# A change to a kernel

A Trainium2 kernel in Tile for eight cores. Each change is traced through the code before it is run; then its result is given, and at the end why.

## The inputs

From the reference program:

~~~python
kernel_name = 'mk_adaln_d1_jaxref_r4_8f7cc7'
_drawn_inputs = setup_float32
def setup_float32(seed: int=0):
    np.random.seed(seed)
    _w = jnp.asarray
    def _L0_attn_setup():
        import jax, jax.numpy as jnp
        import numpy as np
        import math
        DIM = 256
        H = 16
        DK = DIM // H
        SEG = 128
        NN = 2
        DIL = 4
        B, L = (2, 2048)
        def _attn(q, k, v):
            scores = jnp.einsum('bshqd,bshkd->bshqk', q, k) / math.sqrt(q.shape[-1])
            a = jax.nn.softmax(scores, axis=-1)
            return jnp.einsum('bshqk,bshkd->bshqd', a, v)
        key = jax.random.key(0)
        ks = jax.random.split(key, 9)
        scale = 1.0 / math.sqrt(DIM)
        def lin(k):
            return jax.random.normal(k, (DIM, DIM), jnp.float32) * scale
        return {'x': jax.random.normal(ks[0], (B, L, DIM), jnp.float32), 'Wq': lin(ks[1]), 'bq': jnp.zeros((DIM,), jnp.float32), 'Wk': lin(ks[2]), 'bk': jnp.zeros((DIM,), jnp.float32), 'Wv': lin(ks[3]), 'bv': jnp.zeros((DIM,), jnp.float32), 'Wo': lin(ks[4]), 'bo': jnp.zeros((DIM,), jnp.float32)}
    _L0_attn_in = _L0_attn_setup()
    def _L0_ffn_setup():
        import jax, jax.numpy as jnp
        import numpy as np
        B, N, D, E, R, K = (4, 512, 256, 8, 64, 2)
        key = jax.random.key(0)
        ks = jax.random.split(key, 5)
        scale = 0.02
        return {'x': jax.random.normal(ks[0], (B, N, D), dtype=jnp.float32), 'gate_w': jax.random.normal(ks[1], (D, E), dtype=jnp.float32) * scale, 'Wu': jax.random.normal(ks[2], (E, D, R), dtype=jnp.float32) * scale, 'Wv': jax.random.normal(ks[3], (E, D, R), dtype=jnp.float32) * scale, 'Wo': jax.random.normal(ks[4], (E, R, D), dtype=jnp.float32) * scale}
    _L0_ffn_in = _L0_ffn_setup()
    _L0_c = _w((lambda *s: np.random.randn(*s).astype(np.float32) * 0.05)(8, 256))
    _L0_wmod = _w((lambda *s: np.random.randn(*s).astype(np.float32) * 0.05)(256, 6 * 256) * 256 ** (-0.5))
    _d = {'L0_attn_x': _L0_attn_in['x'], 'L0_attn_Wq': _L0_attn_in['Wq'], 'L0_attn_bq': _L0_attn_in['bq'], 'L0_attn_Wk': _L0_attn_in['Wk'], 'L0_attn_bk': _L0_attn_in['bk'], 'L0_attn_Wv': _L0_attn_in['Wv'], 'L0_attn_bv': _L0_attn_in['bv'], 'L0_attn_Wo': _L0_attn_in['Wo'], 'L0_attn_bo': _L0_attn_in['bo'], 'L0_ffn_gate_w': _L0_ffn_in['gate_w'], 'L0_ffn_Wu': _L0_ffn_in['Wu'], 'L0_ffn_Wv': _L0_ffn_in['Wv'], 'L0_ffn_Wo': _L0_ffn_in['Wo'], 'L0_c': _L0_c, 'L0_wmod': _L0_wmod}
    _x0 = _d['L0_attn_x']
    _d['L0_attn_x'] = jax.random.normal(jax.random.fold_in(jax.random.key(0), 1), (8, 2048, 256), dtype=_x0.dtype)
    del _x0
    return _d
def setup_float32(seed=0):
    import zlib
    import numpy as np
    out = dict(_drawn_inputs(seed))
    spreads = {'L0_attn_bq': (0.0, 0.8),
     'L0_attn_bk': (0.0, 0.8),
     'L0_attn_bv': (0.0, 0.1),
     'L0_attn_bo': (0.0, 0.332)}
    factors = {'L0_ffn_gate_w': 8.0, 'L0_ffn_Wu': 8.0, 'L0_ffn_Wv': 8.0, 'L0_ffn_Wo': 8.0}
    for name, (base, spread) in spreads.items():
        noise = np.random.default_rng([zlib.crc32(name.encode()), seed]).standard_normal(out[name].shape)
        drawn = base * np.exp(spread * noise) if base else spread * noise
        out[name] = jnp.asarray(drawn.astype(out[name].dtype))
    for name, factor in factors.items():
        out[name] = (out[name] * factor).astype(out[name].dtype)
    return out
def setup_inputs():
    return {k: jnp.asarray(v).astype(jnp.bfloat16) for k, v in setup_float32(0).items()}
~~~

## The kernel

This version passes the check below.

~~~python
import ml_dtypes
import numpy as np
import concourse.bass as bass
from concourse import mybir
from concourse.libnrt import (
    PhysicalAddress,
    get_dma_mask_from_physical,
    logical_to_physical_core_id,
)
BF = mybir.dt.bfloat16
F32 = mybir.dt.float32
U32 = mybir.dt.uint32
ACT = mybir.ActivationFunctionType
ALU = mybir.AluOpType
AX = mybir.AxisListType
ENG = mybir.EngineType
ALL = ("core_a", "core_b", "hbm")
NSEG, NH, DK = 16, 16, 16
OFFS = (-2, 1, -1, 2)
EPS = 1e-5
CHUNKS = ((0, 4), (4, 4), (8, 4), (12, 1), (13, 3))
BATCH = {39: (0, 1), 57: (2, 3)}
X2B = 3
def input_shard_spec():
    return {
        "L0_attn_x": (ALL, None, None),
        "L0_c": (ALL, None),
    }
def kernel(tc, ins, outs):
    nc = tc.nc
    out = outs[0]
    x_d = ins["L0_attn_x"]
    V, S, G, T = nc.vector, nc.scalar, nc.gpsimd, nc.tensor
    bf = ml_dtypes.bfloat16
    sel_np = np.zeros((8, 4, 128), np.float32)
    for m in range(4):
        for e in range(2):
            sel_np[2 * m + e, m, 64 * e:64 * e + 64] = 1.0
    cst_np = np.zeros((128, 12), np.float32)
    p = np.arange(128)
    cst_np[:, 0] = (p // 16) % 2 == 0
    cst_np[:, 1] = (p // 16) % 2 == 1
    cst_np[:, 2] = EPS
    cst_np[:, 4:12] = np.arange(8)[None, :]
    idn = np.concatenate([np.eye(128), 0.25 * np.eye(128)], axis=1)
    ident_d = nc.inline_tensor(idn.astype(bf), "ident")
    sel_d = nc.inline_tensor(sel_np.astype(bf), "sel")
    cst_d = nc.inline_tensor(cst_np, "cst")
    import contextlib
    with contextlib.ExitStack() as ex:
        cp = ex.enter_context(tc.sbuf_pool(name="const", bufs=1))
        wk = ex.enter_context(tc.sbuf_pool(name="work", bufs=2))
        psS = ex.enter_context(tc.psum_pool(name="psS", bufs=4))
        psO = ex.enter_context(tc.psum_pool(name="psO", bufs=2))
        psM = ex.enter_context(tc.psum_pool(name="psM", bufs=2))
        rp = ex.enter_context(tc.tile_pool(name="rp", bufs=1, space=bass.MemoryType.DRAM))
        dr = ex.enter_context(tc.tile_pool(name="dr", bufs=2, space=bass.MemoryType.DRAM))
        def const(shape, dt, name):
            return cp.tile(shape, dt, name=name)
        x_sb = const([128, NSEG, 256], BF, "x_sb")
        c_col = const([128, 2], BF, "c_col")
        wmod = const([128, 2, 1536], BF, "wmod")
        wq = const([128, 2, 256], BF, "wq")
        wkk = const([128, 2, 256], BF, "wkk")
        wv = const([128, 2, 256], BF, "wv")
        wo = const([128, 2, 256], BF, "wo")
        bcols = const([128, 4, 2], BF, "bcols")
        bo_b = const([128, 256], BF, "bo_b")
        gw = const([128, 2, 8], BF, "gw")
        wu = const([128, 2, 8, 64], BF, "wu")
        wvf = const([128, 2, 8, 64], BF, "wvf")
        wof = const([128, 4, 256], BF, "wof")
        cst = const([128, 12], F32, "cst")
        idt = const([128, 2, 128], BF, "idt")
        sel = const([8, 4, 128], BF, "sel")
        ident, ident4 = idt[:, 0], idt[:, 1]
        mE, mO, epsc = cst[:, 0:1], cst[:, 1:2], cst[:, 2:3]
        iota8 = cst[:, 4:12]
        bq, bk, bv, bo_c = (bcols[:, i] for i in range(4))
        wz = const([128, 256], BF, "wz")
        G.memset(wz[:], 0.0)
        pwz = psM.tile([128, 512], F32, name="pwz", tag="m")
        for _ in range(18):
            T.matmul(pwz[:, 0:256], wz[:, 0:128], wz[:], start=True, stop=True)
        D = nc.sync.dma_start
        wmod_d = ins["L0_wmod"].rearrange("(k p) n -> p k n", p=128)
        def load_x(g):
            D(x_sb[:, g * 4:(g + 1) * 4, :],
              x_d[0, g * 512:(g + 1) * 512, :].rearrange("(t p) c -> p t c", p=128))
        def load_w(t, n):
            D(t[:], ins["L0_attn_" + n].rearrange("(k p) n -> p k n", p=128))
        S.dma_start(c_col[:], ins["L0_c"][0, :].rearrange("(k p) -> p k", p=128))
        S.dma_start(cst[:], cst_d[:])
        load_x(0)
        S.dma_start(wmod[:, :, 0:512], wmod_d[:, :, 0:512])
        D(idt[:], ident_d[:].rearrange("p (i q) -> p i q", i=2))
        S.preload_act_table_set("natural_log_exp_and_others")
        load_w(wkk, "Wk")
        for i, n in enumerate(("bq", "bk")):
            S.dma_start(bcols[:, i], ins["L0_attn_" + n].rearrange("(k p) -> p k", p=128))
        load_w(wq, "Wq")
        load_w(wv, "Wv")
        load_x(1)
        D(wmod[:, :, 512:1024], wmod_d[:, :, 512:1024])
        load_w(wo, "Wo")
        D(wmod[:, :, 1024:1536], wmod_d[:, :, 1024:1536])
        for i, n in enumerate(("bv", "bo")):
            D(bcols[:, 2 + i], ins["L0_attn_" + n].rearrange("(k p) -> p k", p=128))
        D(bo_b[:], ins["L0_attn_bo"][:].partition_broadcast(128))
        D(gw[:], ins["L0_ffn_gate_w"].rearrange("(k p) n -> p k n", p=128))
        D(wof[:], ins["L0_ffn_Wo"].rearrange("(m e) r n -> (e r) m n", e=2))
        load_x(2)
        load_x(3)
        for k in range(2):
            D(wu[:, k], ins["L0_ffn_Wu"][:, k * 128:(k + 1) * 128, :].rearrange("e p r -> p e r"))
            D(wvf[:, k], ins["L0_ffn_Wv"][:, k * 128:(k + 1) * 128, :].rearrange("e p r -> p e r"))
        D(sel[:], sel_d[:])
        kT = const([128, 2, 2048], BF, "kT")
        kd = const([128, 2, 19, 2, 32], BF, "kd")
        qEO = const([128, 2, NSEG, 2, 128], BF, "qEO")
        v_sb = const([128, NSEG, NH, 17], BF, "v_sb")
        VD = const([128, NSEG, 4, NH * 17], BF, "VD")
        xT = const([128, NSEG, 2, 128], BF, "xT")
        VDh = VD.rearrange("p s g (h d) -> p s g h d", d=17)
        V.memset(kd[:, :, 0:3, 0], 0.0)
        V.memset(kd[:, :, 16:19, 1], 0.0)
        V.memset(v_sb[:, :, :, 16:17], 1.0)
        def zero_vd(eng, segs):
            for s in segs:
                eng.memset(VD[:, s], 0.0)
                for s_, g in ((0, 0), (0, 2), (1, 0), (14, 3), (15, 1), (15, 3)):
                    if s_ == s:
                        eng.memset(VDh[32 * g:32 * g + 32, s, g, :, 16:17], 1.0)
        zero_vd(V, range(6))
        ec = const([128, 2], F32, "ec")
        rc = const([128, 2], F32, "rc")
        scf = const([128, 2], F32, "scf")
        schl = const([128, 2, 2], BF, "schl")
        schf = const([128, 2, 2], F32, "schf")
        mod = const([128, 12], F32, "mod")
        ca = const([128, 2], F32, "ca")
        cb = const([128, 2], F32, "cb")
        bqkf = const([128, 2, 2], F32, "bqkf")
        bqf, bkf = bqkf[:, 0], bqkf[:, 1]
        S.activation(ec[:], c_col[:], ACT.Exp, scale=-1.0)
        V.tensor_scalar(ec[:], ec[:], 1.0, None, ALU.add)
        V.reciprocal(rc[:], ec[:])
        V.tensor_tensor(scf[:], c_col[:], rc[:], ALU.mult)
        V.tensor_copy(schl[:, :, 0], scf[:])
        V.tensor_tensor(schl[:, :, 1], scf[:], schl[:, :, 0], ALU.subtract)
        def mod_cols(j0, j1):
            pm = psM.tile([128, 512], F32, name="pm", tag="m")
            for j in range(j0, j1):
                for k in range(2):
                    T.matmul(pm[:, 2 * (j - j0):2 * (j - j0) + 2], wmod[:, k, j * 128:(j + 1) * 128], schl[:, k],
                             start=k == 0, stop=k == 1)
            V.tensor_reduce(mod[:, j0:j1], pm[:, 0:2 * (j1 - j0)].rearrange("p (j i) -> p j i", i=2), AX.X, ALU.add)
        mod_cols(0, 4)
        sa, sb = mod[:, 0:2], mod[:, 6:8]
        V.tensor_scalar(ca[:], mod[:, 2:4], 1.0, None, ALU.add)
        def ln_scale(mv, n, name):
            ln = wk.tile([128, n], F32, name=name + "_ln")
            rs = wk.tile([128, n], F32, name=name + "_rs")
            nm = wk.tile([128, n], F32, name=name + "_nm")
            S.activation(ln[:], mv[:, :, 1], ACT.Ln, bias=epsc)
            S.activation(rs[:], ln[:], ACT.Exp, scale=-0.5)
            V.scalar_tensor_tensor(nm[:], mv[:, :, 0], -1.0, rs[:], ALU.mult, ALU.mult)
            return rs, nm
        def ln_apply(eng, src_of, n, mv, name):
            rs, nm = ln_scale(mv, n, name)
            xh = wk.tile([128, n, 256], BF, name=name + "_xh")
            for t in range(n):
                eng.tensor_scalar(xh[:, t], src_of(t), rs[:, t:t + 1], nm[:, t:t + 1], ALU.mult, ALU.add)
            return xh, rs
        def transpose_mod(xh, hT, ct, n, scale, bias, on_act=False):
            pt = psM.tile([128, n * 128], BF, name="pt", tag="m")
            for t in range(n):
                T.transpose(pt[:, t * 128:(t + 1) * 128], xh[:, t, ct * 128:(ct + 1) * 128], ident)
            if on_act:
                S.activation(hT[:, ct], pt[:], ACT.Identity, bias=bias[:, ct:ct + 1], scale=scale[:, ct:ct + 1])
            else:
                V.tensor_scalar(hT[:, ct], pt[:], scale[:, ct:ct + 1], bias[:, ct:ct + 1], ALU.mult, ALU.add)
        clk = dict(pe=0.0, act=0.0)
        def pe(cols):
            clk["pe"] += cols / 2.1
        def stats1(g):
            st = wk.tile([128, 4, 6], F32, name="st1")
            mv = wk.tile([128, 4, 2], F32, name="mv1")
            for t in range(4):
                V.bn_stats(st[:, t], x_sb[:, g * 4 + t])
                V.bn_aggr(mv[:, t], st[:, t])
            return mv
        def qkv(g):
            first = g == 0
            mv = stats1(g)
            if not first:
                zero_vd(G, range(4 * g + 2, min(4 * g + 6, NSEG)))
                yield 1500
            xh, _ = ln_apply(V if first else G, lambda t: x_sb[:, g * 4 + t], 4, mv, "l1")
            yield 4000
            hT = wk.tile([128, 2, 512], BF, name="l1_hT")
            for ct in range(2):
                transpose_mod(xh, hT, ct, 4, ca, sa, on_act=first and ct == 1)
                pe(512)
                if ct == 1:
                    done.add(("t", g))
                yield 300 + 1500 * ct
            if first:
                V.tensor_copy(bqkf[:], bcols[:, 0:2])
            def k_part(ct):
                cs = slice(ct * 128, ct * 128 + 128)
                pk = psM.tile([128, 512], F32, name="pk", tag="m")
                for k in range(2):
                    T.matmul(pk[:], wkk[:, k, cs], hT[:, k], start=k == 0, stop=k == 1)
                pe(1024)
                sl = slice(g * 512, (g + 1) * 512)
                if first:
                    S.activation(kT[:, ct, sl], pk[:], ACT.Identity, bias=bkf[:, ct:ct + 1])
                else:
                    V.tensor_scalar(kT[:, ct, sl], pk[:], bkf[:, ct:ct + 1], None, ALU.add)
                src = kT[:, ct, sl].rearrange("p (n t) -> p n t", t=128)[:, :, 0:128:4]
                eng = V if first else G
                eng.tensor_copy(kd[:, ct, g * 4:g * 4 + 4, 1], src)
                eng.tensor_copy(kd[:, ct, g * 4 + 3:g * 4 + 7, 0], src)
            def q_part(ct):
                cs = slice(ct * 128, ct * 128 + 128)
                pq = psM.tile([128, 512], F32, name="pq", tag="m")
                for k in range(2):
                    T.matmul(pq[:], wq[:, k, cs], hT[:, k], start=k == 0, stop=k == 1)
                pe(1024)
                qt = wk.tile([128, 4, 128], BF, name="qt")
                V.tensor_scalar(qt[:], pq.rearrange("p (n t) -> p n t", t=128), bqf[:, ct:ct + 1], None, ALU.add)
                eng = V
                eng.tensor_scalar(qEO[:, ct, g * 4:g * 4 + 4, 0], qt[:], mE, None, ALU.mult)
                eng.tensor_scalar(qEO[:, ct, g * 4:g * 4 + 4, 1], qt[:], mO, None, ALU.mult)
            def v_part(t2):
                pv = psM.tile([128, 2, 256], F32, name="pv", tag="m")
                for t in range(2):
                    tt = t2 * 2 + t
                    for k in range(2):
                        T.matmul(pv[:, t], hT[:, k, tt * 128:(tt + 1) * 128], wv[:, k], start=k == 0, stop=k == 1)
                pe(1024)
                s0 = g * 4 + t2 * 2
                S.activation(v_sb[:, s0:s0 + 2, :, 0:16], pv.rearrange("p t (h d) -> p t h d", d=16), ACT.Identity)
                clk["act"] += 478
            k_part(0)
            yield 300
            q_part(0)
            done.add(("half", g))
            yield 300
            if not first:
                k_part(1)
                yield 300
                q_part(1)
                yield 300
            for t2 in range(2):
                v_part(t2)
                yield 300
            for gi, off in enumerate(OFFS):
                n0 = max(g * 4, off)
                n1 = min(g * 4 + 4, NSEG + off)
                (S if first and gi % 2 else nc.sync).dma_start(VD[32 * gi:32 * gi + 32, n0 - off:n1 - off, gi, :],
                                                             v_sb[0:128:4, n0:n1].rearrange("p s h d -> p s (h d)"))
            done.add(("v", g))
            if first:
                yield 0
                k_part(1)
                yield 0
                q_part(1)
            done.add(g)
            yield 300
            for t2 in range(2):
                px = psM.tile([128, 2, 2, 128], BF, name="px", tag="m")
                for t in range(2):
                    for k in range(2):
                        T.transpose(px[:, t, k], x_sb[:, g * 4 + t2 * 2 + t, k * 128:(k + 1) * 128], ident)
                pe(512)
                s0 = g * 4 + t2 * 2
                S.activation(xT[:, s0:s0 + 2], px[:], ACT.Identity)
                clk["act"] += 478
                yield 300
        done = set()
        ones = const([128, 128], BF, "ones")
        onesf = const([128, 128], F32, "onesf")
        scb = const([128, 2, 2, 128], BF, "scb")
        bvb = const([128, 2, 128], BF, "bvb")
        bvf = const([128, 2, 2], F32, "bvf")
        gab = const([128, 512], F32, "gab")
        ga, gb = gab[:, 0:256], gab[:, 256:512]
        wo2 = const([128, 2, 272], BF, "wo2")
        wof2 = const([128, 4, 256], BF, "wof2")
        gbo = const([128, 256], F32, "gbo")
        brow = {nv: const([128, 256], F32, f"brow{nv}") for nv in (2, 3, 4)}
        gwf = const([128, 2, 8], F32, "gwf")
        G0 = const([128, 2, 8], F32, "G0")
        Gc = const([128, 2, 8], F32, "Gc")
        Gx = const([128, 2, 16], BF, "Gx")
        wo2T = const([128, 2, 2, 128], BF, "wo2T")
        WG = const([128, 2, 8], F32, "WG")
        gofs = const([128, 4, 16], F32, "gofs")
        def setup():
            G.memset(ones[:], 1.0)
            G.memset(onesf[:], 1.0)
            G.memset(gofs[:], 0.0)
            V.tensor_copy(schf[:], schl[:])
            for k in range(2):
                for i in range(2):
                    V.tensor_scalar(scb[:, k, i], ones[:], schf[:, k, i:i + 1], None, ALU.mult)
            mod_cols(4, 12)
            V.tensor_scalar(cb[:], mod[:, 8:10], 1.0, None, ALU.add)
            yield 700
            for i, col in enumerate((512, 1280)):
                pg = psM.tile([128, 256], F32, name="pg", tag="m")
                for k in range(2):
                    for hl in range(2):
                        T.matmul(pg[:], scb[:, k, hl], wmod[:, k, col:col + 256],
                                 start=k == 0 and hl == 0, stop=k == 1 and hl == 1)
                g1 = wk.tile([128, 256], F32, name="g1", bufs=1)
                g2 = wk.tile([128, 256], F32, name="g2", bufs=1)
                g3 = wk.tile([128, 256], F32, name="g3", bufs=1)
                V.tensor_copy(g3[:], pg[:])
                G.tensor_scalar(g1[:], g3[:], 0.0, 2.0, ALU.is_ge, ALU.mult)
                V.tensor_scalar(g2[:], g3[:], 0.25, None, ALU.max)
                V.scalar_tensor_tensor(g2[:], g3[:], -1.0, g2[:], ALU.mult, ALU.max)
                V.scalar_tensor_tensor(gab[:, i * 256:i * 256 + 256], g1[:], 1.0, g2[:], ALU.subtract, ALU.mult)
                if i == 0:
                    for k in range(2):
                        V.tensor_tensor(wo2[:, k, 0:256], wo[:, k], ga, ALU.mult)
                    G.tensor_tensor(gbo[:], bo_b[:], ga, ALU.mult)
                else:
                    for m in range(4):
                        G.tensor_tensor(wof2[:, m], wof[:, m], gb, ALU.mult)
                pe(1024)
                yield 700
            V.tensor_copy(bvf[:], bcols[:, 2:4])
            for k in range(2):
                V.tensor_scalar(bvb[:, k], ones[:], bvf[:, 0, k:k + 1], None, ALU.mult)
            pb = psM.tile([128, 256], F32, name="pb", tag="m")
            for k in range(2):
                T.matmul(pb[:], bvb[:, k], wo2[:, k, 0:256], start=k == 0, stop=k == 1)
            for nv in (2, 3, 4):
                V.scalar_tensor_tensor(brow[nv][:], pb[:], 1.0 + 0.25 * nv, gbo[:], ALU.mult, ALU.add)
            yield 700
            G.tensor_copy(gwf[:], gw[:])
            for k in range(2):
                V.tensor_scalar(G0[:, k], gwf[:, k], cb[:, k:k + 1], None, ALU.mult)
            pc = psM.tile([128, 64], F32, name="pc", tag="m")
            for k in range(2):
                T.matmul(pc[:, 0:8], onesf[:], G0[:, k], start=k == 0, stop=k == 1)
            for k in range(2):
                V.scalar_tensor_tensor(Gc[:, k], pc[:, 0:8], -1.0 / 256, G0[:, k], ALU.mult, ALU.add)
            V.tensor_copy(Gx[:, :, 0:8], Gc[:])
            V.tensor_tensor(Gx[:, :, 8:16], Gc[:], Gx[:, :, 0:8], ALU.subtract)
            yield 700
            pw2 = psM.tile([128, 2, 2, 128], BF, name="pw2", tag="m")
            for ka in range(2):
                for ko in range(2):
                    T.transpose(pw2[:, ko, ka], wo2[:, ka, ko * 128:(ko + 1) * 128], ident)
            V.tensor_copy(wo2T[:], pw2[:])
            yield 700
            pwg = psM.tile([128, 2, 16], F32, name="pwg", tag="m")
            for ka in range(2):
                for ko in range(2):
                    T.matmul(pwg[:, ka], wo2T[:, ko, ka], Gx[:, ko], start=ko == 0, stop=ko == 1)
            V.tensor_reduce(WG[:], pwg.rearrange("p k (i e) -> p k e i", i=2), AX.X, ALU.add)
            V.tensor_copy(wo2[:, :, 256:264], WG[:])
            V.tensor_tensor(wo2[:, :, 264:272], WG[:], wo2[:, :, 256:264], ALU.subtract)
            gsg = wk.tile([128, 2], F32, name="gsg", bufs=1)
            gac = wk.tile([128, 2], F32, name="gac", bufs=1)
            V.tensor_scalar(gsg[:], mod[:, 4:6], 0.0, 2.0, ALU.is_ge, ALU.mult)
            V.tensor_scalar(gac[:], mod[:, 4:6], 0.25, None, ALU.max)
            V.scalar_tensor_tensor(gac[:], mod[:, 4:6], -1.0, gac[:], ALU.mult, ALU.max)
            V.scalar_tensor_tensor(gac[:], gsg[:], 1.0, gac[:], ALU.subtract, ALU.mult)
            yield 700
            pbc = psM.tile([128, 64], F32, name="pbc", tag="m")
            for ko in range(2):
                for ka in range(2):
                    T.matmul(pbc[:, ko:ko + 1], wo[:, ka, ko * 128:(ko + 1) * 128], bv[:, ka:ka + 1],
                             start=ka == 0, stop=ka == 1)
            bcol = wk.tile([128, 4, 2], F32, name="bcol", bufs=1)
            for i, nv in enumerate((2, 3, 4)):
                V.scalar_tensor_tensor(bcol[:, i], pbc[:, 0:2], 1.0 + 0.25 * nv, bvf[:, 1], ALU.mult, ALU.add)
            G.tensor_tensor(bcol[:, 0:3], bcol[:, 0:3], gac.unsqueeze(1).to_broadcast([128, 3, 2]), ALU.mult)
            G.tensor_copy(bcol[:, 3], sb)
            bbc = wk.tile([128, 4, 2, 128], F32, name="bbc", bufs=1)
            for i in range(4):
                for k in range(2):
                    V.tensor_scalar(bbc[:, i, k], onesf[:], bcol[:, i, k:k + 1], None, ALU.mult)
            yield 2500
            pgc = psM.tile([128, 64], F32, name="pgc", tag="m")
            for i in range(4):
                for k in range(2):
                    T.matmul(pgc[:, i * 8:i * 8 + 8], bbc[:, i, k], (gwf if i == 3 else Gc)[:, k],
                             start=k == 0, stop=k == 1)
            V.tensor_copy(gofs[:, :, 0:8], pgc[:, 0:32].rearrange("p (i e) -> p i e", e=8))
            done.add("setup")
            yield 700
        def scores(s, ct, rg):
            Sp = psS.tile([128, 2, 256], F32, name="Sp", tag="S")
            rows = slice(32 * rg, 32 * rg + 32)
            q = qEO[rows, ct, s].rearrange("p e t -> p (e t)")
            T.matmul(Sp[:, 0], kT[rows, ct, s * 128:(s + 1) * 128], q, start=True, stop=True)
            T.matmul(Sp[:, 1], kd[rows, ct, s + 1:s + 3].rearrange("p a b t -> p (a b t)"), q,
                     start=True, stop=True)
            return Sp
        def probs(Sp):
            P = wk.tile([128, 2, 2, 128], BF, name="P", bufs=6)
            S.activation(P.rearrange("p c e t -> p (c e t)"), Sp.rearrange("p c t -> p (c t)"), ACT.Exp, scale=0.25)
            return P
        def values(O, s, ct, half, r, P):
            for e in range(2):
                j = 2 * r + e
                h = ct * 8 + half * 4 + j
                T.matmul(O[:, j * 85:j * 85 + 17], P[:, 0, e], v_sb[:, s, h, :], start=True, stop=True)
                T.matmul(O[:, j * 85 + 17:j * 85 + 85], P[:, 1, e],
                         VD[:, s, :, h * 17:(h + 1) * 17], start=True, stop=True)
        def log_z(O):
            lz = wk.tile([128, 20], F32, name="lz", bufs=4)
            S.activation(lz[:], O[:, 0:340].rearrange("p (g d) -> p g d", d=17)[:, :, 16], ACT.Ln)
            return lz
        def normalize(O, lz, ct, half, On):
            rz = wk.tile([128, 20], F32, name="rz", bufs=4)
            S.activation(rz[:], lz[:], ACT.Exp, scale=-1.0)
            h0 = (ct * 8 + half * 4) * 16
            V.tensor_tensor(
                On[:, :, h0:h0 + 64].rearrange("p g (j d) -> p j g d", d=16),
                O[:, 0:340].rearrange("p (j g d) -> p j g d", j=4, d=17)[:, :, :, 0:16],
                rz.rearrange("p (j g) -> p j g", j=4).unsqueeze(3).to_broadcast([128, 4, 5, 16]),
                ALU.mult)
        def seg_post(s, On, ch):
            while "setup" not in done:
                yield 1000
            t = s - ch["s0"]
            nv = sum(0 <= s + o < NSEG for o in OFFS)
            xb = wk.tile([128, 256], F32, name="xb")
            G.tensor_tensor(xb[:], x_sb[:, s], brow[nv][:], ALU.add)
            pa = psM.tile([128, 2, 128], F32, name="pa", tag="m")
            aT = wk.tile([128, 2, 128], BF, name="aT")
            for ct in range(2):
                for gi in range(5):
                    T.matmul(pa[:, ct], On[:, gi, ct * 128:(ct + 1) * 128], ident if gi == 0 else ident4,
                             start=gi == 0, stop=gi == 4)
                pe(640)
                if ct == 0:
                    yield 200
            V.tensor_copy(aT[:], pa[:])
            yield 1500
            py = psM.tile([128, 272], F32, name="py", tag="m")
            for ct in range(2):
                T.matmul(py[:], aT[:, ct], wo2[:, ct], start=ct == 0, stop=False)
            for ct in range(2):
                T.matmul(py[:, 256:272], xT[:, s, ct], Gx[:, ct], start=False, stop=ct == 1)
            V.tensor_tensor(ch["x2"][:, t], py[:, 0:256], xb[:], ALU.add)
            V.tensor_tensor(ch["Lg"][:, t], py[:, 256:272], gofs[:, nv - 2], ALU.add)
            st = wk.tile([128, 6], F32, name="st2")
            V.bn_stats(st[:], ch["x2"][:, t])
            V.bn_aggr(ch["mv"][:, t], st[:])
            pe(600)
            yield 1500
            if t == ch["n"] - 1:
                yield from ffn_pre(ch)
                ch["ready"] = True
        def ffn_pre(ch):
            n, x2, last = ch["n"], ch["x2"], ch["last"]
            E = V if last else G
            yield 1200
            xh, rs = ln_apply(E, lambda t: x2[:, t], n, ch["mv"], "l2")
            Lg = ch["Lg"]
            L = wk.tile([128, n, 8], F32, name="L")
            E.tensor_tensor(L[:], Lg[:, :, 0:8], Lg[:, :, 8:16], ALU.add)
            E.tensor_tensor(L[:], L[:], rs.unsqueeze(2).to_broadcast([128, n, 8]), ALU.mult)
            E.tensor_tensor(L[:], L[:], gofs[:, 3:4, 0:8].to_broadcast([128, n, 8]), ALU.add)
            m8 = wk.tile([128, n, 8], F32, name="m8")
            i8 = wk.tile([128, n, 8], U32, name="i8")
            for t in range(n):
                V.max(m8[:, t], L[:, t])
                V.max_index(i8[:, t], m8[:, t], L[:, t])
            fi = wk.tile([128, n, 2], F32, name="fi")
            V.tensor_copy(fi[:], i8[:, :, 0:2])
            w01 = wk.tile([128, 2, n], F32, name="w01")
            dd = wk.tile([128, n], F32, name="dd")
            V.tensor_tensor(dd[:], m8[:, :, 1], m8[:, :, 0], ALU.subtract)
            if not last:
                yield 1200 + 900 * n
            hT = wk.tile([128, 2, n * 128], BF, name="l2_hT")
            ch["hT"] = hT
            for ct in range(2):
                transpose_mod(xh, hT, ct, n, cb, sb)
                pe(n * 128)
                yield 300
            S.activation(dd[:], dd[:], ACT.Exp)
            V.tensor_scalar(w01[:, 1], dd[:], 1.0, None, ALU.add)
            V.reciprocal(w01[:, 0], w01[:, 1])
            V.tensor_tensor(w01[:, 1], w01[:, 0], dd[:], ALU.mult)
            wsel = wk.tile([128, 2, n, 8], F32, name="wsel")
            for i in range(2):
                V.tensor_tensor(wsel[:, i], iota8.unsqueeze(1).to_broadcast([128, n, 8]),
                                fi[:, :, i:i + 1].to_broadcast([128, n, 8]), ALU.is_equal)
                E.tensor_tensor(wsel[:, i], wsel[:, i],
                                w01[:, i].unsqueeze(2).to_broadcast([128, n, 8]), ALU.mult)
            wg = wk.tile([128, n, 8], BF, name="wg")
            E.tensor_tensor(wg[:], wsel[:, 0], wsel[:, 1], ALU.add)
            if not last:
                yield 2500
            pw = psM.tile([8, n * 128], BF, name="pw", tag="m")
            for t in range(n):
                T.transpose(pw[:, t * 128:(t + 1) * 128], wg[:, t], ident)
            wT = wk.tile([8, n * 128], BF, name="wT")
            ch["wT"] = wT
            V.tensor_copy(wT[:], pw[:])
            if not last:
                wd = dr.tile([8, n * 128], BF, name="wd")
                D(wd[:], wT[:])
                wb = wk.tile([128, 4, n * 128], BF, name="wb")
                ch["wb"] = wb
                for e in range(2):
                    D(wb[e * 64:(e + 1) * 64],
                      wd.rearrange("(m e) t -> e m t", e=2)[e].partition_broadcast(64))
            pe(n * 128)
            yield 300
        def ffn_up(ch):
            n, hT, last = ch["n"], ch["hT"], ch["last"]
            N = n * 128
            sT = wk.tile([128, 4, N], BF, name="sT")
            ch["sT"] = sT
            for m in range(4):
                pu, pv = (psS.tile([128, 512], F32, name=nm, tag="S") for nm in ("pu", "pvf"))
                for pp, w in ((pu, wu), (pv, wvf)):
                    for k in range(2):
                        T.matmul(pp[:, 0:N], w[:, k, 2 * m:2 * m + 2].rearrange("p e r -> p (e r)"), hT[:, k],
                                 start=k == 0, stop=k == 1)
                su = wk.tile([128, N], BF, name="su")
                S.activation(su[:], pu[:, 0:N], ACT.Silu)
                sv = wk.tile([128, N], BF, name="sv", bufs=4)
                V.tensor_tensor(sv[:], pv[:, 0:N], su[:], ALU.mult)
                if last:
                    pwb = psM.tile([128, N], F32, name="pwb", tag="m")
                    T.matmul(pwb[:], sel[:, m], ch["wT"][:], start=True, stop=True)
                    V.tensor_tensor(sT[:, m], sv[:], pwb[:], ALU.mult)
                else:
                    (V if m % 2 else G).tensor_tensor(sT[:, m], sv[:], ch["wb"][:, m], ALU.mult)
                pe(4 * N)
                clk["act"] += 478
        def ffn_down(ch):
            n, x2 = ch["n"], ch["x2"]
            ot = wk.tile([128, n, 256], BF, name="ot")
            for t0 in range(0, n, 2):
                w = min(2, n - t0)
                po = psM.tile([128, 2, 256], F32, name="po", tag="m")
                for t in range(w):
                    for m in range(4):
                        T.matmul(po[:, t], ch["sT"][:, m, (t0 + t) * 128:(t0 + t + 1) * 128], wof2[:, m],
                                 start=m == 0, stop=m == 3)
                    pe(1024)
                    if t == 0 and w == 2:
                        yield 200
                V.tensor_tensor(ot[:, t0:t0 + w], po[:, 0:w], x2[:, t0:t0 + w], ALU.add)
                yield 300
            send(ch, ot)
            yield 300
        def out_view(b0, b1, s0, n):
            return out[b0:b1, s0 * 128:(s0 + n) * 128, :].rearrange("b (t p) c -> p b t c", p=128)
        def send(ch, ot):
            s0, n = ch["s0"], ch["n"]
            rs = cc.sems[ch["i"]]
            rv = ch["recv"]
            for arm in tc.SwitchCoreId([ENG.Pool], n=128):
                r = arm.logical % 8
                me = int(arm) % 128
                root_l = arm.logical - r
                root = logical_to_physical_core_id(root_l, arm.node_id_4, trn_type="TRN2")
                if r == 0:
                    total = 0
                    for q in range(1, 8):
                        src = logical_to_physical_core_id(root_l + q, arm.node_id_4, trn_type="TRN2")
                        total += bin(get_dma_mask_from_physical(src, root)).count("1")
                    cc.wait_inc(rs, total, acquire=[rv[:]])
                    G.dma_start(out_view(0, 1, s0, n), ot[:].unsqueeze(1))
                    G.dma_start(out[1:8, s0 * 128:(s0 + n) * 128, :], rv[1:8])
                else:
                    pa = PhysicalAddress.from_phys(root, node_id=arm.node_id_4)
                    cc.remote_dma(
                        rv[r].rearrange("(t p) c -> p t c", p=128), ot[:],
                        remote_sem=rs, pid=pa.pnc, routing_id=pa.rid,
                        dma_engine_mask=get_dma_mask_from_physical(me, root))
        CH = []
        for i, (s0, n) in enumerate(CHUNKS):
            CH.append(dict(i=i, s0=s0, n=n, last=i == len(CHUNKS) - 1, ready=False,
                           recv=rp.tile([8, n * 128, 256], BF, name=f"recv{i}"),
                           Lg=const([128, n, 16], F32, f"Lg{i}"),
                           mv=const([128, n, 2], F32, f"mv2_{i}")))
        by_seg = {c["s0"] + t: c for c in CH for t in range(c["n"])}
        cc = ex.enter_context(tc.collective(replica_groups=[list(range(8))],
                                            shared_outs=[c["recv"][:] for c in CH], sems=len(CH)))
        cc.wait_entry_barrier(synchronizes=[c["recv"][:] for c in CH])
        ex.enter_context(tc.manual_schedule(engines={ENG.Activation, ENG.PE}))
        tasks = []
        def add(gen, first=False):
            tasks.insert(0 if first else len(tasks), [clk["pe"], gen])
        def step(now=None):
            for tk in list(tasks):
                if now is None or tk[0] <= now:
                    try:
                        d = next(tk[1])
                        tk[0] = clk["pe"] + d
                        return True
                    except StopIteration:
                        tasks.remove(tk)
            return False
        def fill(until):
            while clk["pe"] < until:
                if not step(clk["pe"]):
                    clk["pe"] += 50
        def drain(until=lambda: not tasks):
            for _ in range(2000):
                if until():
                    return
                if not step(clk["pe"]):
                    clk["pe"] += 50
            raise RuntimeError("the task list made no progress")
        def run(gen):
            for _ in gen:
                pass
        q0, q1 = qkv(0), qkv(1)
        next(q0)
        next(q0)
        next(q0)
        next(q1)
        next(q1)
        while ("half", 0) not in done:
            next(q0)
        UNITS = [(s, ct, half) for s in range(NSEG) for ct in range(2) for half in range(2)]
        Sps = {}
        def do_scores(u):
            s, ct, half = UNITS[u]
            if ct == 1 and s == 0:
                drain(lambda: 0 in done)
            if s % 4 == 2 and s < 14:
                drain(lambda: s // 4 + 1 in done)
            Sps[u] = [scores(s, ct, 2 * half + r) for r in range(2)]
            pe(650)
            clk["s"] = clk["pe"]
        do_scores(0)
        clk["act"] = clk["pe"] + 300
        while ("v", 0) not in done:
            next(q0)
        add(q0)
        add(q1)
        add(setup())
        On = {}
        pend = None
        for u, (s, ct, half) in enumerate(UNITS):
            if u == 10:
                drain(lambda: "setup" in done)
            if (ct, half) == (0, 0):
                On[s] = wk.tile([128, 5, 256], BF, name="On", bufs=4)
                if s == by_seg[s]["s0"]:
                    by_seg[s]["x2"] = wk.tile([128, by_seg[s]["n"], 256], F32, name="x2", bufs=X2B)
                if s in (3, 7):
                    add(qkv(s // 4 + 2))
            clk["act"] = max(clk["act"], clk["s"] + 100)
            Pa = probs(Sps[u][0])
            clk["act"] += 478
            a_done = clk["act"]
            if pend is not None:
                ps, pct, ph, pO, pP = pend
                values(pO, ps, pct, ph, 1, pP)
                lz = log_z(pO)
                clk["act"] += 68
            Pc = probs(Sps[u][1])
            clk["act"] += 478
            if pend is not None:
                normalize(pO, lz, pct, ph, On[ps])
                clk["act"] += 110
                if (pct, ph) == (1, 1):
                    add(seg_post(ps, On.pop(ps), by_seg[ps]), first=True)
                    tasks[0][0] += 1500
            if u in BATCH:
                chs = [CH[i] for i in BATCH[u]]
                drain(lambda: all(c["ready"] for c in chs))
                S.preload_act_table_set("silu_and_others")
                clk["act"] = max(clk["act"], clk["pe"]) + 1283
                for c in chs:
                    ffn_up(c)
                S.preload_act_table_set("natural_log_exp_and_others")
                clk["act"] = max(clk["act"], clk["pe"]) + 1283
                for c in chs:
                    add(ffn_down(c), first=True)
                    tasks[0][0] += 3500
            if u + 1 < len(UNITS):
                do_scores(u + 1)
            fill(a_done + 100)
            if u == 0:
                drain(lambda: ("t", 1) in done)
            Ot = psO.tile([128, 512], F32, name="O", tag="O")
            values(Ot, s, ct, half, 0, Pa)
            pe(640)
            pend = (s, ct, half, Ot, Pc)
            fill(clk["act"] + 50)
        ps, pct, ph, pO, pP = pend
        values(pO, ps, pct, ph, 1, pP)
        normalize(pO, log_z(pO), pct, ph, On[ps])
        add(seg_post(ps, On.pop(ps), by_seg[ps]), first=True)
        drain(lambda: CH[-1]["ready"])
        S.preload_act_table_set("silu_and_others")
        ffn_up(CH[-1])
        add(ffn_down(CH[-1]))
        drain()
~~~

## The check

Each version is built for the chip and then run in the instruction-level simulator with its race detector on. The run must end, and the outputs must be finite and agree with the reference within bounds. A version can fail by a data race, a semaphore race, a deadlock, NaN or inf, wrong values, a read of memory that it has not written, or a refusal by the build. The simulator fills memory that was never written with NaN and refuses most reads of bytes that still belong to an earlier tile. Tile gives a tile its slot at its first write; tiles of one tag take their slots in the order in which the code first writes them, while other ready work may be reordered; a deadlock over slots is found when the kernel is built. The race detector takes semaphore waits and drains, with what follows from them, as order. Queue order serves between TensorE's matmuls and transposes, except in the row-tile case below; on another engine it does not order a compute instruction's write after an earlier compute instruction's read, whatever the distance. It also counts as data races, when nothing orders them, two engines on one PSUM bank and 32-partition quadrant, reads included; two matmuls from different row tiles of one tiling mode into one bank and quadrant; and two Pool instructions in which different Q7 cores both read or both write the same 16 partitions, the cores being counted from each operand's start partition. A wait on an engine's compute instruction covers its earlier compute instructions. Most reads of SBUF or PSUM bytes last written under another tensor's name are refused, padding included.

## Change 1, to the kernel above

~~~diff
--- before.py
+++ after.py
@@ -79,9 +79,12 @@
         bq, bk, bv, bo_c = (bcols[:, i] for i in range(4))
         wz = const([128, 256], BF, "wz")
         G.memset(wz[:], 0.0)
-        pwz = psM.tile([128, 512], F32, name="pwz", tag="m")
-        for _ in range(18):
-            T.matmul(pwz[:, 0:256], wz[:, 0:128], wz[:], start=True, stop=True)
+        pwz = psO.tile([128, 512], F32, name="pwz", tag="O")
+        def warm(n, dst=None):
+            d = pwz[:, 0:256] if dst is None else dst
+            for _ in range(n):
+                T.matmul(d, wz[:, 0:128], wz[:, 0:d.shape[-1]], start=True, stop=True)
+        warm(16)
         D = nc.sync.dma_start
         wmod_d = ins["L0_wmod"].rearrange("(k p) n -> p k n", p=128)
         def load_x(g):
@@ -131,7 +134,7 @@
                 for s_, g in ((0, 0), (0, 2), (1, 0), (14, 3), (15, 1), (15, 3)):
                     if s_ == s:
                         eng.memset(VDh[32 * g:32 * g + 32, s, g, :, 16:17], 1.0)
-        zero_vd(V, range(6))
+        zero_vd(G, range(6))
         ec = const([128, 2], F32, "ec")
         rc = const([128, 2], F32, "rc")
         scf = const([128, 2], F32, "scf")
@@ -156,6 +159,7 @@
                              start=k == 0, stop=k == 1)
             V.tensor_reduce(mod[:, j0:j1], pm[:, 0:2 * (j1 - j0)].rearrange("p (j i) -> p j i", i=2), AX.X, ALU.add)
         mod_cols(0, 4)
+        warm(18)
         sa, sb = mod[:, 0:2], mod[:, 6:8]
         V.tensor_scalar(ca[:], mod[:, 2:4], 1.0, None, ALU.add)
         def ln_scale(mv, n, name):
@@ -202,6 +206,8 @@
             for ct in range(2):
                 transpose_mod(xh, hT, ct, 4, ca, sa, on_act=first and ct == 1)
                 pe(512)
+                if first:
+                    warm(5 + 3 * ct)
                 if ct == 1:
                     done.add(("t", g))
                 yield 300 + 1500 * ct
@@ -246,6 +252,8 @@
             k_part(0)
             yield 300
             q_part(0)
+            if first:
+                warm(10)
             done.add(("half", g))
             yield 300
             if not first:
@@ -441,8 +449,6 @@
                     T.matmul(pa[:, ct], On[:, gi, ct * 128:(ct + 1) * 128], ident if gi == 0 else ident4,
                              start=gi == 0, stop=gi == 4)
                 pe(640)
-                if ct == 0:
-                    yield 200
             V.tensor_copy(aT[:], pa[:])
             yield 1500
             py = psM.tile([128, 272], F32, name="py", tag="m")
@@ -552,8 +558,6 @@
                         T.matmul(po[:, t], ch["sT"][:, m, (t0 + t) * 128:(t0 + t + 1) * 128], wof2[:, m],
                                  start=m == 0, stop=m == 3)
                     pe(1024)
-                    if t == 0 and w == 2:
-                        yield 200
                 V.tensor_tensor(ot[:, t0:t0 + w], po[:, 0:w], x2[:, t0:t0 + w], ALU.add)
                 yield 300
             send(ch, ot)
@@ -607,10 +611,11 @@
                     except StopIteration:
                         tasks.remove(tk)
             return False
-        def fill(until):
+        def fill(until, spare):
             while clk["pe"] < until:
                 if not step(clk["pe"]):
-                    clk["pe"] += 50
+                    warm(1, spare)
+                    pe(168)
         def drain(until=lambda: not tasks):
             for _ in range(2000):
                 if until():
@@ -689,14 +694,15 @@
                     tasks[0][0] += 3500
             if u + 1 < len(UNITS):
                 do_scores(u + 1)
-            fill(a_done + 100)
+            spare = (pend[3] if pend is not None else pwz)[:, 344:512]
+            fill(a_done + 100, spare)
             if u == 0:
                 drain(lambda: ("t", 1) in done)
             Ot = psO.tile([128, 512], F32, name="O", tag="O")
             values(Ot, s, ct, half, 0, Pa)
             pe(640)
             pend = (s, ct, half, Ot, Pc)
-            fill(clk["act"] + 50)
+            fill(clk["act"] + 50, Ot[:, 344:512])
         ps, pct, ph, pO, pP = pend
         values(pO, ps, pct, ph, 1, pP)
         normalize(pO, log_z(pO), pct, ph, On[ps])
~~~

### Trace

**Step 1. Hunks in order.**
- H1: `pwz` moves from psM tag "m" to psO tag "O" (2 slots). A helper `warm(n, dst)` issues zero matmuls, and `warm(16)` replaces the 18.
- H2: `zero_vd` for segments 0..5 moves from VectorE to Pool and writes VD.
- H3: `warm(18)` after `mod_cols(0, 4)`, into pwz.
- H4: `warm(5 + 3 * ct)` in qkv(0) after each `transpose_mod`.
- H5: `warm(10)` after `q_part(0)` of qkv(0).
- H6, H7: a `yield 200` goes between the two halves of `pa`, and another between the two `po` tokens.
- H8: `fill(until, spare)` emits one warm matmul per idle step, and `pe(168)` (80 ns) replaces 50 ns.
- H9: `spare` is columns 344:512 of `pend[3]` or of `pwz`; the second fill uses `Ot[:, 344:512]`.

**Step 2. Operands of warm.** The default destination is `pwz[:, 0:256]`, with stationary `wz[:, 0:128]` and moving `wz[:, 0:256]`. With a spare, `d.shape[-1]` is 512-344=168, so moving is `wz[:, 0:168]`. K=128, M=128 and 168 fp32 columns fit one 2 KiB bank, ending at byte 2048. Operands are bf16 in SBUF and output is fp32 in PSUM. `wz` is [128, 256] and is written by `G.memset(wz[:], 0.0)` before any use. All is legal and finite.

**Step 3. Slots of psO.** First writes of tag "O" come in the order pwz, O0, O1, O2. pwz takes one slot and O0 the other. O1 needs pwz released. Which access of pwz is last? H3 stands before the units. H4 and H5 lie in q0 before `done.add(("half", 0))`, which the `while ("half", 0) not in done` loop finishes before unit 0. At u=0 `pend` is None, so the first fill uses pwz, ahead of `values(Ot...)`. At u=1 `spare` is O0. So every pwz access precedes O1's first write on the PE queue, and no slot cycle arises.

Middle trip, u=20: the first fill touches O19, then O20 is written into O18's slot. O18's last accesses are unit 19's first fill and the normalize before it, both earlier. Last trip, u=63: the first fill touches O62, then O63; the second fill touches O63, and the tail `values` and `normalize` follow. The rotation holds.

**Step 4. Does a warm matmul damage O?** `start=True` clears written-bits over the whole bank on all four quadrants. The Trainium skill's PSUM page says that only bits are cleared, and data outside the output stays. In O every matmul in `values` is itself `start=True, stop=True`, so none adds onto a partial sum. O's data sits in columns 0..339 (j=3: 255+85=340), and the spare begins at 344. `log_z` and `normalize` both read `O[:, 0:340]`. Values are untouched.

**Step 5. Same bank, two engines.** At unit u the order is `values(pO, ..., 1)`, `log_z(pO)` on ScalarE, `normalize` on VectorE, then `fill(a_done + 100, spare)` writing pO's bank. Disjoint columns would still collide physically. Spare and reads are slices of one tile, Ot, and Tile serialises any same-bank pair of two engines within a tensor. So the warm matmul waits for both readers. In the other fill, Ot has had only PE writes; its readers come one unit later, after another PE write they wait on.

Between PE writes into the bank, warm and `values` both contract over 128 partitions, hence no differing row tiles. The 32-row matmuls of `scores` write psS banks only. Queue order serves.

**Step 6. Can that new PE wait close a cycle?** PE now stalls on normalize(u-1) before later PE work. Normalize needs rz from ScalarE, which stands behind `probs(Sps[u][1])`; those scores were issued in unit u-1. It also needs O(u-1), issued already, and On[s]. On has 4 slots: On[4], first written by the normalize emitted at u=17, needs the `pa` matmuls of seg_post(0). That task is added at u=4, and setup is drained at u=10. It then stands ahead of qkv(2) in the list, with about 520 ns idle PE per unit and `pa` costing 305 ns. Warm is emitted only when no task is eligible. For later s the lead is 12 units. VectorE is not manually ordered, so unready work need not sit in front of normalize. No cycle.

**Step 7. Clock change.** Idle steps of 80 ns instead of 50 shift when tasks resume. Is a slot order reversed? Hard gates remain: `drain(lambda: s // 4 + 1 in done)`, setup at u=10, and chunk readiness at u=39 and 57. x2 has 3 buffers; chunk 3 (s=12) writes x2 after u=52, while ffn_down(0) and (1) are due 3500 ns after u=39, at roughly 1.1 µs per unit. l2_hT for chunks 0 and 1 is freed by ffn_up at 39, before chunk 2's after u=48. Margins are many units. An idle step always advances `clk["pe"]`, and a task that is stepped is put off by its delay or moves on towards its end, so the loop ends.

**Step 8. Removed yields.** `pa` and `po` previously stayed open across a switch to another task; now both halves are issued together. No wait or pe count goes with the yields. Each psM tile is held for less of the queue, so the two "m" slots see less pressure. With pwz out of tag "m", pm simply becomes its first tile.

**Step 9. Pool memsets.** For s=0: `memset(VD[:, 0], 0.0)` on 128 partitions, then g=0 on partitions 0..31 and g=2 on 64..95. Counting cores from the start partition, the second writes 64..79 with core 0, where the full memset used core 4. The bytes overlap (column 16 of each head), so an order is needed. The g=0 and g=2 memsets touch disjoint partitions.

Next writers are qkv(0)'s DMAs into `VD[32 * gi:..., n0 - off:n1 - off, gi, :]`. For gi=0, off=-2, they cover segments 2..5; for gi=3, off=2, segments 0..1. All were zeroed first, and the dependency passes from Pool to the DMA queue as a tracked one. Segments 6..9 come from qkv(1) as before. Pool memset of bf16 SBUF is legal.

**Step 10. Weighing.** No fault found. The riskiest access is the warm matmul into pO's bank beside `log_z` and `normalize`; it is closed by `spare` being `pend[3][:, 344:512]`, a slice of the very tile that is read, so bank-level ordering applies. What remains is a small chance of a slot-order cycle through the shifted task times. The forecast is a pass.

Verdict before the run: it passes the check (chance of passing: 87 in 100).

### Result

The version passed the check.

## Why change 1 passed

A near version deadlocked:

~~~text
concourse.bass_interp.DeadlockException: Deadlock detected!
Tile py_3833 (needed by I-3834, InstMatmult from kernel.py::458) is waiting for a slot of tag 'm' of pool 'psM' (bufs=2); all of that tag's slots are held by pa_3826, po_3810.
If the tiles on a line above must be live at the same time, raise bufs= for their tag or give some of them another tag.
Core 0, ins I-3835, InstMatmult from kernel.py::458 deadlocked waiting for instruction I-3834, InstMatmult from kernel.py::458 to start in instruction I-3835
Core 0, ins I-3836, InstMatmult from kernel.py::460 deadlocked waiting for instruction I-3835, InstMatmult from kernel.py::458 to start in instruction I-3836
[cut]
~~~

From that version to this one:

~~~diff
--- before.py
+++ after.py
@@ -450,6 +450,4 @@
                              start=gi == 0, stop=gi == 4)
                 pe(640)
-                if ct == 0:
-                    yield 200
             V.tensor_copy(aT[:], pa[:])
             yield 1500
@@ -561,6 +559,4 @@
                                  start=m == 0, stop=m == 3)
                     pe(1024)
-                    if t == 0 and w == 2:
-                        yield 200
                 V.tensor_tensor(ot[:, t0:t0 + w], po[:, 0:w], x2[:, t0:t0 + w], ALU.add)
                 yield 300
~~~

The weak place is tag "m" of psM: it has two slots, and PE is under `manual_schedule`, so its instructions stay in the written order. A tile left half written across a `yield` keeps its slot until a later PE instruction completes it and its reader has finished.

The near version yielded inside `pa` and inside `po`. Its message shows `py_3833` waiting while `pa_3826` and `po_3810` hold both slots. Six ids lie between `pa_3826` and `py_3833`, too few for `pa`'s ten matmuls, so only the `ct == 0` half had been issued; a `po` that still holds its slot fits the same state, with only its first token issued. The missing matmuls stand behind `py`'s on PE, and without them `V.tensor_copy(aT[:], pa[:])` and the add into `ot` cannot free a slot. That is a cycle, found while building.

Here, with both `yield 200` lines gone, all matmuls of a `pa` or `po` are issued before `step` can switch tasks, so their readers need no later PE work and each slot comes free. The deciding rule, slot at first write in code order, comes from the stated check; the slot count comes from the code and the message.

The starting kernel also had those yields. Only the order its task clock gave (`clk["pe"] += 50` per idle step) kept the tiles from meeting; no structure did.

On a chip. No chip run of this version is shown, and a pass in the simulator leaves that open.

The trace in hindsight. The forecast was right. Step 8 touched the deciding place, "stayed open across a switch to another task", but closed it as less pressure and never followed two open tiles plus a third to a cycle.

Step 1 words H6 and H7 as if a `yield 200` were put between the halves; the diff removes both, as step 8 says.

Step 6 is false in "`pa` costing 305 ns": `pe(640)` runs once per `ct`, so 1280 / 2.1 is about 610 ns. "For later s the lead is 12 units" is also off: `seg_post(s)` is added at u=4s+4 and On[s+4] is first written at u=4s+17, a lead of 13.

Step 7 tested x2 and l2_hT margins but no psM order. The "idle PE" time of step 6 is the task model's, not measured. The pass settles the doubt of step 10 about a slot cycle, and the ordering of the spare-column matmuls, for the build and simulator.

To carry over. When PE order is fixed by hand and tasks are interleaved by a modelled clock, check whether a task can yield with a PSUM tile half written. Count such open tiles plus the next tile of the tag against `bufs`, above all when the idle step or task delays change.
